# A change to a kernel

A Trainium2 kernel in Tile. Each change is traced through the code before it is run; then its result is given, and at the end why.

## The inputs

The reference program's inputs, by name, type and shape:

~~~text
x: float32 [64, 11, 11, 128]
L0_conv_in_proj_w: float32 [512, 128]
L0_conv_conv_w: float32 [256, 256, 3]
L0_conv_conv_b: float32 [256]
L0_conv_x_proj_w: float32 [2, 40, 121]
L0_conv_dt_proj_w: float32 [2, 121, 8]
L0_conv_dt_proj_b: float32 [2, 121]
L0_conv_A_logs: float32 [242, 16]
L0_conv_Ds: float32 [242]
L0_conv_norm_w: float32 [121]
L0_conv_norm_b: float32 [121]
L0_conv_out_proj_w: float32 [128, 256]
L0_ffn_gate_w: float32 [64, 128]
L0_ffn_gate_b: float32 [64]
L0_ffn_weight1: float32 [64, 129, 512]
L0_ffn_weight2: float32 [64, 513, 128]
L1_conv_in_proj_w: float32 [512, 128]
L1_conv_conv_w: float32 [256, 256, 3]
L1_conv_conv_b: float32 [256]
L1_conv_x_proj_w: float32 [2, 40, 121]
L1_conv_dt_proj_w: float32 [2, 121, 8]
L1_conv_dt_proj_b: float32 [2, 121]
L1_conv_A_logs: float32 [242, 16]
L1_conv_Ds: float32 [242]
L1_conv_norm_w: float32 [121]
L1_conv_norm_b: float32 [121]
L1_conv_out_proj_w: float32 [128, 256]
L1_ffn_W: float32 [128, 128]
L1_ffn_V: float32 [128, 128]
L1_ffn_gamma: float32 [128]
L1_ffn_beta: float32 [128]
L2_conv_in_proj_w: float32 [512, 128]
L2_conv_conv_w: float32 [256, 256, 3]
L2_conv_conv_b: float32 [256]
L2_conv_x_proj_w: float32 [2, 40, 121]
L2_conv_dt_proj_w: float32 [2, 121, 8]
L2_conv_dt_proj_b: float32 [2, 121]
L2_conv_A_logs: float32 [242, 16]
L2_conv_Ds: float32 [242]
L2_conv_norm_w: float32 [121]
L2_conv_norm_b: float32 [121]
L2_conv_out_proj_w: float32 [128, 256]
L2_ffn_W: float32 [128, 128]
L2_ffn_V: float32 [128, 128]
L2_ffn_gamma: float32 [128]
L2_ffn_beta: float32 [128]
L3_conv_in_proj_w: float32 [512, 128]
L3_conv_conv_w: float32 [256, 256, 3]
L3_conv_conv_b: float32 [256]
L3_conv_x_proj_w: float32 [2, 40, 121]
L3_conv_dt_proj_w: float32 [2, 121, 8]
L3_conv_dt_proj_b: float32 [2, 121]
L3_conv_A_logs: float32 [242, 16]
L3_conv_Ds: float32 [242]
L3_conv_norm_w: float32 [121]
L3_conv_norm_b: float32 [121]
L3_conv_out_proj_w: float32 [128, 256]
L3_ffn_sigma: float32 [16]
L3_ffn_phi: float32 [4096, 16]
L3_ffn_M_u: float32 [4, 3, 128, 128]
L3_ffn_M_phi_plus: float32 [4, 16, 128, 128]
L3_ffn_M_phi_minus: float32 [4, 16, 128, 128]
L3_ffn_log_weights: float32 [4]
L3_ffn_gumbel: float32 [4]
~~~

## The kernel

This version passes the check below. Parts that the changes do not touch are left out, as marked.

~~~python
from contextlib import ExitStack
import concourse.bass as bass
import concourse.tile as tile
from concourse import mybir
from concourse._compat import with_exitstack
from concourse.masks import make_identity
F32 = mybir.dt.float32
BF16 = mybir.dt.bfloat16
AF = mybir.ActivationFunctionType
ALU = mybir.AluOpType
AX = mybir.AxisListType
PSUM = bass.MemoryType.PSUM
# ... lines 13 to 15 left out
L = 256
# ... lines 17 to 19 left out
class Ctx:
    def __init__(self, tc, a, out, const, X, nb):
# ... lines 22 to 27 left out
        self.eps5 = const.tile([128, 1], F32, name="eps5")
        nc.vector.memset(self.eps5, 1e-5)
def bcast(ap, n):
    return ap.unsqueeze(2).to_broadcast([ap.shape[0], ap.shape[1], n])
def layer_norm(cx, pool, dst, src, eps):
    nc = cx.nc
    G = src.shape[1]
# ... lines 35 to 37 left out
    for i in range(G):
        nc.vector.bn_stats(st[:, i, :], src[:, i, :])
# ... lines 40 to 42 left out
    nc.scalar.activation(r[:, 0, :], r[:, 0, :], AF.Exp, scale=-0.5)
    nc.vector.scalar_tensor_tensor(r[:, 1, :], mv[:, :, 0], -1.0, r[:, 0, :], ALU.mult, ALU.mult)
    def apply():
        for i in range(G):
            nc.scalar.activation(
                dst[:, i, :], src[:, i, :], AF.Identity, bias=r[:, 1, i : i + 1], scale=r[:, 0, i : i + 1]
# ... lines 49 to 56 left out
CB = 8
# ... lines 58 to 63 left out
class Conv:
    def __init__(self, cx, l, src, dst):
        self.cx, self.nc, self.l, self.src, self.dst = cx, cx.nc, l, src, dst
        self.NC = cx.NB // CB
        self.plan = {}
    def weights(self, setup, fixed, ps):
        cx, nc, a = self.cx, self.nc, self.cx.a
        p = f"L{self.l}_conv_"
        def load(pool, name, shape, src):
            t = pool.tile(shape, F32, name=name)
            nc.sync.dma_start(t, src)
# ... lines 75 to 93 left out
    def made(self, setup, fixed, ps, in_x, conv_wT, x_dt, dt_wT):
        cx, nc, a = self.cx, self.nc, self.cx.a
        p = f"L{self.l}_conv_"
        af = self.A.rearrange("p k d -> p (k d)")
        nc.scalar.activation(af, af, AF.Exp)
# ... lines 99 to 105 left out
        for j in range(3):
# ... lines 107 to 109 left out
            nc.scalar.copy(self.w_conv[:, j, :], pw)
# ... lines 111 to 113 left out
        for k in range(2):
            pw = ps.tile([D, D], F32, name="pdt", tag="mm")
            nc.tensor.matmul(pw, x_dt[:, k, :], dt_wT[:, k, :], start=True, stop=True)
            nc.scalar.copy(self.w_dt[:D, k, :D], pw)
# ... lines 118 to 123 left out
    def buffers(self, fixed, work, ps_f, dram):
        cx, nc, NC = self.cx, self.nc, self.NC
        self.work = work
        self.H = [fixed.tile([128, 2 * L, 16], F32, name="H"), cx.HX.rearrange("p (a w) -> p a w", w=16)]
        self.spare = [x.rearrange("p a w -> p (a w)") for x in self.H]
# ... lines 129 to 131 left out
        self.Cz = [fixed.tile([128, 64, CB], F32, name=f"Cz{i}") for i in range(4)]
# ... lines 133 to 143 left out
    def rsqrt(self, r, mv, eps):
        self.nc.scalar.activation(r[:, 0, :], mv[:, :, 1], AF.Ln, bias=eps)
        self.nc.scalar.activation(r[:, 0, :], r[:, 0, :], AF.Exp, scale=-0.5)
    def shift(self, r, mv):
        self.nc.vector.scalar_tensor_tensor(r[:, 1, :], mv[:, :, 0], -1.0, r[:, 0, :], ALU.mult, ALU.mult)
    def lead(self, c):
# ... lines 150 to 152 left out
        def begin():
# ... lines 154 to 156 left out
            else:
                nc.sync.dma_start(s["x"], self.src(c * CB, CB))
# ... lines 159 to 176 left out
        def normal(b):
            x, r = s["x"], s["r"]
            for i in (b, b + 1):
                nc.scalar.activation(
                    x[:, i, :], s["in"][:, i, :], AF.Identity, bias=r[:, 1, i : i + 1], scale=r[:, 0, i : i + 1]
# ... lines 182 to 186 left out
        def turned(b):
            nc.scalar.copy(self.xnT[c % 2][:, b : b + 4, 1 : D + 1], s["pt"])
# ... lines 189 to 197 left out
        def convd(b):
            if c > 0:
                nc.scalar.copy(self.t[:D, b : b + 2, :], s["pc"])
# ... lines 201 to 222 left out
    def steps(self, c, k, start, apart, late):
        nc, work, out = self.nc, self.work, []
        alone = c == 0 and k == 0
        for b in range(0, CB, 2):
            s = {}
            tb = self.t[:, b : b + 2, :].rearrange("p b l -> p (b l)")
            def tile(n, b=b):
                if alone:
                    at = 1024 * b + 512 * ("relu", "abs", "w", "ln").index(n)
                    return self.spare[0][:, at : at + 512]
                tag, bufs = ("abs", 1) if n == "ln" else (n, 2 if n == "relu" else 1)
                return work.tile([128, 512], F32, name=n, tag=tag, bufs=bufs)
# ... lines 235 to 244 left out
            def e(s=s, tile=tile):
                nc.scalar.activation(s["p"], s["abs"], AF.Exp, scale=-1.0)
# ... lines 247 to 254 left out
            def less(s=s):
                nc.vector.scalar_tensor_tensor(s["p"], s["w"], -1.0, s["p"], ALU.add, ALU.subtract)
# ... lines 257 to 259 left out
            def first(s=s):
                s["d"] = work.tile([128, 3, 512], BF16, name="d", bufs=2)
                nc.scalar.copy(s["d"][:, 0, :], s["relu"])
# ... lines 263 to 265 left out
            def rest(s=s):
                less = nc.vector if alone else nc.gpsimd
                less.tensor_sub(s["relu"], s["relu"], s["d"][:, 0, :])
            def second(s=s):
                nc.scalar.copy(s["d"][:, 1, :], s["relu"])
# ... lines 271 to 278 left out
            at = start + b // 2 * apart
# ... lines 280 to 282 left out
            for i, f in ((late, u), (late + 1, rest), (late + 2.5, second), (2 * late + 2, third), (2 * late + 4, store)):
                out.append((at + i, f))
        return sorted(out, key=lambda x: x[0])
    def aside(self, c):
        nc, work, ops = self.nc, self.work, []
        s = {}
        for b in range(0, CB, 2):
# ... lines 290 to 293 left out
            def bcd(b=b):
                if b == 0:
                    s["bc"] = work.tile([4 * NS, 2, 512], F32, name="bc", tag="x", bufs=1)
                nc.scalar.copy(s["bc"][:, b // 2 % 2, :], s["pb"])
# ... lines 298 to 302 left out
        for b in range(0, CB, 2):
            def scaled(b=b):
                s["ps"] = self.ps.tile([128, 2, L], F32, name="ps", tag="mm")
                nc.scalar.activation(s["ps"], self.t[:, b : b + 2, :], AF.Copy, scale=self.Ds[:, 0:1])
            def skip(b=b):
                if b == 0:
                    s["s"] = work.tile([128, 2, 2, L], F32, name="s", tag="x", bufs=1)
                nc.vector.scalar_tensor_tensor(
                    s["s"][:, b // 2 % 2], self.t[:, b : b + 2, ::-1], self.Ds[:, 1:2], s["ps"], ALU.mult, ALU.add
# ... lines 312 to 316 left out
    def gate(self, c):
        nc, ops, s = self.nc, [], {}
        for h in range(2):
            for q in range(2):
# ... lines 321 to 329 left out
                def keep(h=h, q=q):
                    if h == 0 and q == 0:
                        self.g = self.work.tile([128, 2, CB * D], F32, name="g", bufs=1)
                    nc.scalar.copy(
# ... lines 334 to 340 left out
    def tail(self, c):
        nc, work, out = self.nc, self.work, []
        for q in range(2):
            cols = slice(4 * q * D, (4 * q + 4) * D)
            s = {}
            for h in range(2):
# ... lines 347 to 374 left out
                def scales2(s=s):
                    self.rsqrt(s["r"], s["mv"], self.cx.eps5)
                def scales3(s=s):
                    self.shift(s["r"], s["mv"])
                def normal(h=h, s=s, i0=0):
                    z, r = s["z", h], s["r"]
                    for i in (i0, i0 + 1):
                        nc.scalar.activation(
                            z[:, i, :], z[:, i, :], AF.Identity, bias=r[:, 1, i : i + 1], scale=r[:, 0, i : i + 1]
# ... lines 384 to 389 left out
            def xload(q=q, s=s):
                s["x"] = work.tile([D, 4, C], F32, name="xo", bufs=2)
                nc.sync.dma_start(s["x"], self.src(c * CB + 4 * q, 4))
            def proj(what, i, s=s, q=q):
                if i == 0:
                    s["po"] = self.ps.tile([D, 4, C], F32, name="po", tag="mm")
                for h in range(2):
# ... lines 397 to 400 left out
                    nc.tensor.matmul(s["po"][:, i, :], lhs, self.out_wT[:, h, :], start=(h == 0), stop=(h == 1))
            def add(j, s=s):
                nc.vector.scalar_tensor_tensor(
                    s["x"].rearrange("p b c -> p (b c)"),
                    s["po"].rearrange("p b c -> p (b c)"),
                    self.norm[:, j : j + 1],
                    s["x"].rearrange("p b c -> p (b c)"),
                    ALU.mult,
                    ALU.add,
# ... lines 410 to 413 left out
            out += [(g - 6, xload), (g + 4, lambda f=add: f(1)), (z + 4, lambda f=add: f(0)), (z + 5, store)]
# ... lines 415 to 417 left out
    def last(self, c):
        nc, H, D4 = self.nc, self.spare[0], 4 * D
        blocks = [(q, h) for h in range(2) for q in range(2)]
        s = {}
        for k, (q, h) in enumerate(blocks):
            s[q, h] = dict(
                y=H[:, 2048 + 512 * k : 2048 + 512 * k + D4],
                st=H[:, 4096 + 24 * k : 4120 + 24 * k].rearrange("p (i x) -> p i x", x=6),
                r=H[:, 4224 + 8 * k : 4232 + 8 * k].rearrange("p (x i) -> p x i", i=4),
                pk=self.da[(k + 1) % 4].rearrange("p j l -> p (j l)"),
            )
        ts = [H[:, 1024 * q : 1024 * q + 1024].rearrange("p (i l) -> p i l", l=L) for q in range(2)]
        xo, po = {}, {}
        def sides():
            for q in range(2):
                nc.sync.dma_start(ts[q], self.sD[c, :, 4 * q : 4 * q + 4, :])
            for q in range(2):
                xo[q] = self.work.tile([D, 4 * C], F32, name="xo", bufs=2)
                nc.sync.dma_start(xo[q].rearrange("p (b c) -> p b c", c=C), self.src(c * CB + 4 * q, 4))
# ... lines 437 to 439 left out
        def proj(q, z):
            for i in range(4):
                for h in range(2):
                    x = s[q, h]["y"][:, i * D : i * D + D] if z else self.g[:, h, (4 * q + i) * D : (4 * q + i + 1) * D]
                    nc.tensor.matmul(
                        po[q][:, i * C : i * C + C], x, self.out_wT[:, h, :], start=(h == 0), stop=(h == 1)
                    )
            j = 0 if z else 1
            nc.vector.scalar_tensor_tensor(xo[q], po[q], self.norm[:, j : j + 1], xo[q], ALU.mult, ALU.add)
        def ahead():
# ... lines 450 to 456 left out
            for q, pool, tag in ((0, self.ps, "mm"), (1, self.ps_d, "pd")):
                po[q] = pool.tile([D, 4 * C], F32, name="po", tag=tag)
                proj(q, False)
        def finish():
# ... lines 461 to 464 left out
            for k in range(6):
                if k < 4:
# ... lines 467 to 472 left out
                    self.rsqrt(b["r"], b["mv"], self.cx.eps5)
                if 0 < k < 5:
# ... lines 475 to 477 left out
                    for i in range(4):
                        z = b["z"][:, i, :]
                        nc.scalar.activation(
                            z, z, AF.Identity, bias=b["r"][:, 1, i : i + 1], scale=b["r"][:, 0, i : i + 1]
# ... lines 482 to 491 left out
    def load_r(self, m, q):
# ... lines 493 to 497 left out
        src = rows[840 * q : 840 * q + 120 * n].rearrange("(i r) l -> r i l", r=120)
        nc.sync.dma_start(R[:, :n, :], src)
# ... lines 500 to 508 left out
    def own_c(self, m, u):
        C = self.bc[m, "Cp"]
        C = C[:, L - 1 - 64 * u : (L - 65 - 64 * u if u < 3 else None) : -1] if m % 2 else C[:, 64 * u : 64 * u + 64]
        self.nc.gpsimd.tensor_mul(
            self.Cz[u],
# ... lines 514 to 547 left out
    def exps(self, g):
        m, p = divmod(g, PAIRS)
        for j in range(self.channels(p)):
            x = self.da[g % RING][:, j, 1:]
            d = 2 * p + j
            self.nc.scalar.activation(x, x, AF.Exp, scale=self.A[:, m % 2, d : d + 1])
    def scan(self, g):
# ... lines 555 to 559 left out
        self.nc.vector.tensor_tensor_scan(
            self.H[dq % 2][:, :n, p - DQ[dq][0]],
# ... lines 562 to 564 left out
            ALU.mult,
            ALU.add,
        )
    def by_c(self, m, dq, slot):
        w = DQ[dq][1]
        H = self.H[dq % 2].rearrange("p (j l) w -> p l j w", l=L)
        for q in range(4):
            place = 8 * slot + 2 * q
            if m % 2:
                l = L - 1 - place
                h = H[:, l : (l - 2 if l > 1 else None) : -1, :, :w]
            else:
                h = H[:, place : place + 2, :, :w]
            self.nc.tensor.matmul(
                self.yb[32 * q : 32 * q + 16, slot % 8, :, :, :w],
                self.Cz[slot // 8][:, place % 64 : place % 64 + 2, :].rearrange("p l b -> p (l b)"),
# ... lines 581 to 583 left out
                skip_group_check=True,
            )
    def keep_y(self, m, dq, part):
        nc = self.nc
        def put(dst, src):
            if m % 2:
                nc.vector.tensor_add(dst, dst, src)
            else:
                nc.scalar.copy(dst, src)
# ... lines 593 to 618 left out
    def run(self):
# ... lines 620 to 632 left out
        for c in range(NC):
            s = STEPS * c
            if c + 1 < NC:
                begin, norms, convs = self.lead(c + 1)
                self.at(s - 7 if c else 19, begin)
                a, b, e, apart, late, f = (24, 42, 66, 8.3, 2, 101) if c == 0 else (0, 16, 48, 11.6, 6, 95)
                self.lay(norms, s + a, s + a + 16)
                self.lay(convs, s + b, s + e)
                self.lay_at(self.steps(c + 1, 0, s + e + 1, apart, late))
                self.lay_at(self.steps(c + 1, 1, s + f, (139 - f) / 4 if c == 0 else 11.6, late))
# ... lines 643 to 703 left out
def conv_part(cx, v):
    tc, l = cx.tc, v.l
    with ExitStack() as ctx:
        enter = ctx.enter_context
        enter(tc.manual_schedule())
        fixed = enter(tc.tile_pool(name=f"cf{l}", bufs=1))
        dram = enter(tc.tile_pool(name=f"cd{l}", bufs=1, space=DRAM))
        v.ps = enter(tc.tile_pool(name=f"cp{l}", bufs=1, space=PSUM))
# ... lines 712 to 717 left out
def moe_layer(cx, l, load):
# ... lines 719 to 721 left out
    EG = 4
    with ExitStack() as ctx:
        enter = ctx.enter_context
        keep = enter(tc.tile_pool(name=f"mk{l}", bufs=1))
        wload = enter(tc.tile_pool(name=f"mw{l}", bufs=4))
        work = enter(tc.tile_pool(name=f"mx{l}", bufs=2))
        dram = enter(tc.tile_pool(name=f"md{l}", bufs=1, space=DRAM))
        ps = enter(tc.tile_pool(name=f"mp{l}", bufs=4, space=PSUM))
        ps2 = enter(tc.tile_pool(name=f"mq{l}", bufs=2, space=PSUM))
# ... lines 731 to 746 left out
        def stats(g):
            s[g]["xn"] = work.tile([D, GB, C], F32, name="xn", bufs=4)
            s[g]["apply"] = layer_norm(cx, work, s[g]["xn"], X[:, GB * g : GB * g + GB, :], cx.eps5)
        def turn(g):
            s[g]["xT"] = []
            for h in range(2):
# ... lines 753 to 756 left out
                nc.scalar.copy(s[g]["xT"][h], pt)
# ... lines 758 to 763 left out
        def exps(g):
# ... lines 765 to 768 left out
            nc.scalar.activation(pr, pr, AF.Exp)
# ... lines 770 to 790 left out
        def pool(g):
# ... lines 792 to 797 left out
            nc.scalar.copy(pooled[:, :, GB * g : GB * g + GB].rearrange("c e b -> c b e"), pq)
# ... lines 799 to 816 left out
        for e0 in range(0, E, EG):
# ... lines 818 to 822 left out
            po = ps2.tile([NB, EG, C], F32, name="po")
            for i0 in range(0, EG, 2):
# ... lines 825 to 837 left out
                for i in range(2):
                    for q in range(4):
                        nc.tensor.matmul(
                            po[:, i0 + i, :], hid[:, i * 4 + q, :], w2g[:, i0 + i, q, :], start=(q == 0), stop=(q == 3)
                        )
            og = work.tile([NB, EG, C], F32, name="og")
            nc.vector.tensor_copy(og, po)
# ... lines 845 to 864 left out
def scale_weights(cx, l, keep):
# ... lines 866 to 874 left out
    nc.scalar.activation(sw, sw, AF.Exp)
# ... lines 876 to 884 left out
    for i in range(1, 4):
        nc.vector.tensor_scalar(left, seen, -1.0, 1.0, ALU.mult, ALU.add)
# ... lines 887 to 891 left out
NZ = [t1 for _, t1 in BANDS[:3]]
R0 = (0, NZ[0], NZ[0] + NZ[1], NZ[0] + NZ[1] + NZ[2])
def stu_filters(cx, l, keep):
# ... lines 895 to 919 left out
    W = cx.W
    for z in range(3):
        nc.vector.tensor_scalar_mul(W[:, R0[z] : R0[z] + NZ[z]], F[:, : NZ[z]], ws[:, z : z + 1])
    return sw
def rnn_layer(cx, l, load):
# ... lines 925 to 927 left out
    with ExitStack() as ctx:
        enter = ctx.enter_context
        keep = enter(tc.tile_pool(name=f"rk{l}", bufs=1))
        work = enter(tc.tile_pool(name=f"rx{l}", bufs=2))
        ps = enter(tc.tile_pool(name=f"rp{l}", bufs=4, space=PSUM))
# ... lines 933 to 944 left out
        def norm(b0):
            xn = work.tile([D, GB, C], F32, name="xn", bufs=3)
            layer_norm(cx, work, xn, X[:, b0 : b0 + GB, :], cx.eps5)()
# ... lines 948 to 952 left out
        for b0 in range(0, NB, GB):
# ... lines 954 to 960 left out
            for b in range(0, GB, 4):
# ... lines 962 to 965 left out
                nc.scalar.copy(xT[-1], pt)
# ... lines 967 to 976 left out
        nc.scalar.activation(sc[:, 0:1], mv[:, 1:2], AF.Sqrt, bias=cx.eps5)
# ... lines 978 to 983 left out
        for t0 in range(0, D, TS):
            n = min(TS, D - t0)
            nc.vector.tensor_scalar(
                wx[:, t0 : t0 + n, :], wx[:, t0 : t0 + n, :], sc[:, 0:1], sc[:, 1:2], ALU.mult, ALU.add
            )
            pst = ps_s.tile([C, TS, NB], F32, name="pst")
            nc.tensor.matmul(
                pst[:, :n, :], ident, wx[:, t0 : t0 + n, :], start=True, stop=False, skip_group_check=True
            )
            for j in range(n):
                t = t0 + j
                if t > 0:
                    nc.tensor.matmul(
                        pst[:, j, :], VT, ys[:, t - 1, :], start=False, stop=(j == n - 1), skip_group_check=True
# ... lines 998 to 1005 left out
def stu_layer(cx, l, load):
# ... lines 1007 to 1013 left out
    with ExitStack() as ctx:
        enter = ctx.enter_context
        keep = enter(tc.tile_pool(name=f"sk{l}", bufs=1))
        work = enter(tc.tile_pool(name=f"sx{l}", bufs=2))
        ps = enter(tc.tile_pool(name=f"sp{l}", bufs=3, space=PSUM))
# ... lines 1019 to 1027 left out
        for f in range(0, 16, 8):
            pf = ps.tile([D, 8, N3], F32, name="pf", tag="mm")
            nc.tensor.matmul(pf, turned, ahead[:, f : f + 8, T3:], start=True, stop=True)
            nc.scalar.copy(filt[:, f : f + 8, :], pf)
# ... lines 1032 to 1044 left out
        for i in range(4):
# ... lines 1046 to 1049 left out
            else:
                nc.vector.scalar_tensor_tensor(MU[:, z], MU[:, z], sw[:, i : i + 1], MU[:, z + 1], ALU.mult, ALU.add)
# ... lines 1052 to 1055 left out
        def leave(dst, src):
            nonlocal turn
            turn += 1
            if turn % 2:
                nc.vector.tensor_copy(dst, src)
            else:
                nc.scalar.copy(dst, src)
        def turned_in(b0):
            u = work.tile([D, GB, C], F32, name="u", bufs=3)
            layer_norm(cx, work, u, X[:, b0 : b0 + GB, :], cx.eps5)()
# ... lines 1066 to 1071 left out
        def matrices(i):
            for c0 in range(CC * i, min(CC * i + CC, C * C), CC // 5):
# ... lines 1074 to 1077 left out
                pa = ps.tile([R0[3], CC // 5], F32, name="pa", tag="mm")
                nc.tensor.matmul(pa[:, :n], cx.W, m[:, :n], start=True, stop=True)
                ka = work.tile([R0[3], CC // 5], F32, name="ka")
                leave(ka[:, :n], pa[:, :n])
                nc.sync.dma_start(cx.KD[:, cols], ka[:, :n])
# ... lines 1083 to 1112 left out
        for z in (2, 1, 0):
            t0, t1 = BANDS[z]
            n = t1 - t0
            per = min(512 // n, NB)
            out = ps_a.tile([C, 4, 512], F32, name="out")
            for k0 in range(0, NZ[z], KL):
                kn = min(KL, NZ[z] - k0)
                K = work.tile([C, KL, C], F32, name="K", bufs=3)
                r0 = R0[z] + k0
                nc.sync.dma_start(K[:, :kn, :], cx.KD[r0 : r0 + kn].rearrange("r (d e) -> d r e", e=C))
                if k0 == 0:
                    nc.vector.tensor_add(K[:, :3, :], K[:, :3, :], MU[:, z])
                for k in range(k0, k0 + kn):
                    s0 = max(t0, k)
                    for i in range(-(-NB // per)):
                        b0, bn = i * per, min(per, NB - i * per)
                        nc.tensor.matmul(
                            out[:, i, : bn * n].rearrange("p (b t) -> p b t", t=n)[:, :, s0 - t0 :],
                            K[:, k - k0, :],
                            uT[:, b0 : b0 + bn, s0 - k : t1 - k],
                            start=(k == 0),
                            stop=(k == NZ[z] - 1),
                            skip_group_check=True,
                        )
            for i in range(-(-NB // per)):
                b0, bn = i * per, min(per, NB - i * per)
                leave(oT[:, b0 : b0 + bn, t0:t1], out[:, i, : bn * n].rearrange("p (b t) -> p b t", t=n))
        for b0 in range(0, end, GB):
            turned_out(b0)
        last_band(end, u)
        turned_out(end)
FFN = (moe_layer, rnn_layer, rnn_layer, stu_layer)
@with_exitstack
def metaformer_kernel(ctx: ExitStack, tc: tile.TileContext, a: dict, out: bass.AP):
    nc = tc.nc
    x = a["x"]
    NB = x.shape[0]
    const = ctx.enter_context(tc.tile_pool(name="const", bufs=1))
    cx = Ctx(tc, a, out, const, None, NB)
    xr = x.rearrange("b h w c -> (h w) b c")
    outr = out.rearrange("b h w c -> (h w) b c")
    dram = ctx.enter_context(tc.tile_pool(name="between", bufs=1, space=DRAM))
    mid = [dram.tile([D, NB, C], F32, name=f"mid{i}") for i in range(7)]
    GB = min(8, NB)
    def part(t):
        return lambda b, n: t[:, b : b + n, :]
    def mixer(l):
        v = Conv(cx, l, part(xr if l == 0 else mid[2 * l - 1]), part(mid[2 * l]))
        kept, passing = ExitStack(), ExitStack()
        pool = kept.enter_context(tc.tile_pool(name=f"cw{l}", bufs=1))
        setup = passing.enter_context(tc.tile_pool(name=f"cs{l}", bufs=1))
        ps = passing.enter_context(tc.tile_pool(name=f"cv{l}", bufs=1, space=PSUM))
        return v, kept, passing, lambda: v.weights(setup, pool, ps)
    hold = ctx.enter_context(tc.tile_pool(name="hold", bufs=1))
    cx.HX = hold.tile([128, NB * C], F32, name="HX")
    cx.X = cx.HX[:D].rearrange("p (b c) -> p b c", c=C)
    cx.W = const.tile([128, R0[3]], F32, name="W")
    cx.KD = dram.tile([R0[3], C * C], F32, name="KD")
    v, kept, passing, weights = mixer(0)
    weights()()
    passing.close()
    for l in range(4):
        conv_part(cx, v)
        kept.close()
        if l < 3:
            v, kept, passing, weights = mixer(l + 1)
        dst = outr if l == 3 else mid[2 * l + 1]
        FFN[l](cx, l, weights if l < 3 else lambda: None)
        for b0 in range(0, NB, GB):
            nc.sync.dma_start(dst[:, b0 : b0 + GB, :], cx.X[:, b0 : b0 + GB, :])
        if l < 3:
            passing.close()
    bursts(cx)
def bursts(cx):
    tc, nc = cx.tc, cx.nc
    M = cx.a["L3_ffn_M"]
    with ExitStack() as ctx:
        enter = ctx.enter_context
        enter(tc.manual_schedule())
        keep = enter(tc.tile_pool(name="bk", bufs=1))
        ps = enter(tc.tile_pool(name="bp", bufs=1, space=PSUM))
# ... lines 1194 to 1205 stand in the diff
        wide = 128 * 256
        def apart():
            nc.vector.memset(W, 0.0)
# ... lines 1209 to 1269 stand in the diff
                )
# ... lines 1271 to 1294 stand in the diff
    r = {"x": v["x"]}
    for l in range(4):
        p = f"L{l}_conv_"
        w = v[p + "in_proj_w"]
        r[p + "in_x"] = w[:L]
        r[p + "in_zT"] = w[L:].T
        r[p + "conv_wT"] = v[p + "conv_w"].transpose(2, 1, 0)
        r[p + "conv_b"] = v[p + "conv_b"].reshape(1, L)
        r[p + "x_dt"] = v[p + "x_proj_w"][:, :8].transpose(1, 0, 2)
        r[p + "x_bc"] = v[p + "x_proj_w"][:, 8:].transpose(2, 0, 1).reshape(D, 4 * NS)
        r[p + "dt_wT"] = v[p + "dt_proj_w"].transpose(2, 0, 1)
        r[p + "dt_b"] = v[p + "dt_proj_b"]
        r[p + "A_logs"] = v[p + "A_logs"].reshape(2, D, NS).transpose(0, 2, 1)
        r[p + "Ds"] = v[p + "Ds"].reshape(2, D).T
        r[p + "norm"] = np.stack([v[p + "norm_w"], v[p + "norm_b"]], axis=1)
        r[p + "out_wT"] = v[p + "out_proj_w"].T
    r["L0_ffn_gate_wT"] = v["L0_ffn_gate_w"].T
    r["L0_ffn_gate_b"] = v["L0_ffn_gate_b"].reshape(E, 1)
    r["L0_ffn_weight1"] = v["L0_ffn_weight1"]
    r["L0_ffn_weight2"] = v["L0_ffn_weight2"]
    r["L0_ffn_b1"] = v["L0_ffn_weight1"][:, C].reshape(E, 4, 128).transpose(2, 0, 1)
    for l in (1, 2):
        p = f"L{l}_ffn_"
        r[p + "WT"] = v[p + "W"].T
        r[p + "VT"] = v[p + "V"].T
        r[p + "gamma_beta"] = np.stack([v[p + "gamma"], v[p + "beta"]], axis=1)
    r["L3_ffn_phi"] = np.concatenate([np.zeros((16, D - 1), np.float32), v["L3_ffn_phi"][:D].T], axis=1)
    r["L3_ffn_sigma"] = v["L3_ffn_sigma"].reshape(1, 16)
    r["L3_ffn_log_weights"] = v["L3_ffn_log_weights"].reshape(1, 4)
    r["L3_ffn_gumbel"] = v["L3_ffn_gumbel"].reshape(1, 4)
    M = np.concatenate([v["L3_ffn_M_phi_plus"], v["L3_ffn_M_phi_minus"]], axis=1)
    r["L3_ffn_M"] = M.reshape(4 * 32, C * C)
    r["L3_ffn_M_u"] = v["L3_ffn_M_u"]
    sign = np.where(np.arange(D) % 2 == 0, 1.0, -1.0).astype(np.float32)
    r["sgn"] = np.stack([sign, -sign], axis=1)
    return {k: np.ascontiguousarray(x) for k, x in r.items()}
def kernel(**inputs):
    import concourse.bacc as bacc
    from concourse.bass_utils import run_bass_kernel_spmd
    arrays = laid_out(inputs)
    nc = bacc.Bacc("TRN2", target_bir_lowering=False, num_devices=1)
    aps = {
        k: nc.dram_tensor(f"in_{k}_dram", x.shape, mybir.dt.from_np(x.dtype), kind="ExternalInput").ap()
        for k, x in arrays.items()
    }
    out = nc.dram_tensor("out_0_dram", arrays["x"].shape, F32, kind="ExternalOutput").ap()
    with tile.TileContext(nc) as tc:
        metaformer_kernel(tc, aps, out)
    r = run_bass_kernel_spmd(nc, [{f"in_{k}_dram": x for k, x in arrays.items()}], core_ids=[0])
    return r.results[0]["out_0_dram"]
~~~

## The check

Each version is built for the chip and then run in the instruction-level simulator with its race detector on. The run must end, and the outputs must be finite and agree with the reference within bounds. A version can fail by a data race, a semaphore race, a deadlock, NaN or inf, wrong values, a read of memory that it has not written, or a refusal by the build. The simulator fills memory that was never written with NaN and refuses most reads of bytes that still belong to an earlier tile. Tile gives a tile its slot at its first write; tiles of one tag take their slots in the order in which the code first writes them, while other ready work may be reordered; a deadlock over slots is found when the kernel is built. The race detector takes semaphore waits and drains, with what follows from them, as order. Queue order serves between TensorE's matmuls and transposes, except in the row-tile case below; on another engine it does not order a compute instruction's write after an earlier compute instruction's read, whatever the distance. It also counts as data races, when nothing orders them, two engines on one PSUM bank and 32-partition quadrant, reads included; two matmuls from different row tiles of one tiling mode into one bank and quadrant; and two Pool instructions in which different Q7 cores both read or both write the same 16 partitions, the cores being counted from each operand's start partition. A wait on an engine's compute instruction covers its earlier compute instructions. Most reads of SBUF or PSUM bytes last written under another tensor's name are refused, padding included.

## Change 1, to the kernel above

~~~diff
--- before.py
+++ after.py
@@ -1194,12 +1194,11 @@
         W = keep.tile([128, 8, 1024], F32, name="W8")
         H = cx.HX.rearrange("p (a w) -> p a w", w=16)
         Cz = keep.tile([128, 64, 8], F32, name="Cb")
-        src = keep.tile([128, 8, 256], F32, name="Sb")
+        late = keep.tile([128, 4096], F32, name="late")
         rest = [keep.tile([128, 512], F32, name=f"rest{i}") for i in range(2)]
         po = [ps.tile([128, 512], F32, name=f"po{i}") for i in range(4)]
         nc.vector.memset(cx.HX, 0.0)
         nc.vector.memset(Cz, 0.0)
-        nc.vector.memset(src, 0.0)
         for x in rest + po:
             nc.vector.memset(x, 0.0)
         flat = lambda offset, ap: bass.AP(tensor=M.tensor, offset=M.offset + offset, ap=ap)
@@ -1209,61 +1208,47 @@
         N = 24
         apart()
         for i in range(N):
+            nc.sync.dma_start(W[:, i % 8], flat(1024 * i, [[122880, 16], [16384, 8], [1, 1024]]))
+        apart()
+        for i in range(4 * N):
+            w = W.rearrange("p a (d l) -> p (a d) l", l=256)
+            nc.sync.dma_start(w[:, i % 32], flat(256 * i, [[0, 16], [wide, 8], [1, 256]]))
+        apart()
+        for i in range(N):
+            for b in (0, 4, 1, 5, 2, 6, 3, 7):
+                nc.sync.dma_start(W[b : b + 121 : 8, i % 8], flat(wide * b + 1024 * i, [[0, 16], [1, 1024]]))
+        apart()
+        for i in range(N // 2):
+            for b in (0, 4, 1, 5, 2, 6, 3, 7):
+                w = W.rearrange("p (a two) x -> p a (two x)", two=2)
+                nc.sync.dma_start(w[b : b + 121 : 8, i % 4], flat(wide * b + 2048 * i, [[0, 16], [1, 2048]]))
+        apart()
+        for i in range(N // 2):
+            for b in (0, 1, 4, 5, 2, 3, 6, 7):
+                w = W.rearrange("p (a two) x -> p a (two x)", two=2)
+                nc.sync.dma_start(w[16 * b : 16 * b + 16, i % 4], flat(wide * b + 2048 * i, [[0, 16], [1, 2048]]))
+        apart()
+        for i in range(N):
+            nc.sync.dma_start(W[:, i % 8], flat(1024 * i, [[32768, 32], [0, 4], [1, 1024]]))
+        apart()
+        nc.sync.dma_start(late[:4], flat(0, [[16384, 4], [1, 4096]]))
+        nc.sync.dma_start(late[:12], flat(0, [[16384, 12], [1, 4096]]))
+        for i in range(N):
             nc.sync.dma_start(W[:, i % 8], flat(1024 * i, [[0, 16], [wide, 8], [1, 1024]]))
         apart()
         for i in range(N):
-            nc.sync.dma_start(W[:, i % 8], flat(1024 * i, [[wide, 16], [0, 8], [1, 1024]]))
+            for h in range(2):
+                (nc.sync if h else nc.scalar).dma_start(
+                    W[64 * h : 64 * h + 64, i % 8], flat(1024 * i, [[0, 16], [wide, 4], [1, 1024]])
+                )
         apart()
-        for i in range(N):
-            nc.sync.dma_start(W[:, i % 8], flat(1024 * (i % 16), [[16384, 128], [1, 1024]]))
-        apart()
-        for i in range(N):
-            nc.sync.dma_start(W[:, i % 8], flat(1024 * i, [[0, 16], [wide + 1024, 8], [1, 1024]]))
-        apart()
-        for i in range(N):
-            nc.sync.dma_start(W[:, i % 8], flat(8192 * i, [[0, 16], [1024, 8], [1, 1024]]))
-        apart()
-        for i in range(N):
-            nc.sync.dma_start(W[:, i % 8, :512], flat(512 * i, [[0, 16], [wide, 8], [1, 512]]))
-        apart()
-        for i in range(N):
-            (nc.sync if i % 2 else nc.scalar).dma_start(W[:, i % 8], flat(1024 * i, [[0, 16], [wide, 8], [1, 1024]]))
-        apart()
-        for i in range(N // 2):
-            w = W[:, 2 * (i % 4) : 2 * (i % 4) + 2].rearrange("p a x -> p (a x)")
-            nc.sync.dma_start(w, flat(2048 * i, [[0, 16], [wide, 8], [1, 2048]]))
-        apart()
-        for i in range(N):
-            nc.sync.dma_start(W[:, i % 8], flat(1024 * i, [[0, 16], [wide, 8], [1, 1024]]))
-            nc.sync.dma_start(src[:, i % 8], flat(256 * i, [[16384, 128], [1, 256]]))
-        apart()
+        Hc = cx.HX
         for i in range(96):
             for q in range(4):
                 nc.tensor.matmul(
-                    po[0][32 * q : 32 * q + 16, 64 * (i % 8) : 64 * (i % 8) + 64],
-                    Cz[:, 2 * (i % 32) : 2 * (i % 32) + 2, :].rearrange("p l b -> p (l b)"),
-                    H[:, 8 * (i % 32) + 2 * q : 8 * (i % 32) + 2 * q + 4],
-                    start=True,
-                    stop=True,
-                    skip_group_check=True,
-                )
-        Hw = cx.HX.rearrange("p (l w) -> p l w", w=32)
-        for i in range(96):
-            for q in range(4):
-                nc.tensor.matmul(
-                    po[1][32 * q : 32 * q + 32, 8 * (i % 64) : 8 * (i % 64) + 8],
-                    Hw[:, 64 * q + i % 64],
+                    po[0][32 * q : 32 * q + 32, 8 * (i % 64) : 8 * (i % 64) + 8],
+                    Hc[:, 64 * q + i % 64 :: 256],
                     Cz[:, i % 64],
-                    start=True,
-                    stop=True,
-                    skip_group_check=True,
-                )
-        for i in range(96):
-            for q in range(2):
-                nc.tensor.matmul(
-                    po[2][64 * q : 64 * q + 64, 64 * (i % 8) : 64 * (i % 8) + 64],
-                    Cz[:, 8 * (i % 8) : 8 * (i % 8) + 8, :].rearrange("p l b -> p (l b)"),
-                    H[:, 8 * (i % 32) + 4 * q : 8 * (i % 32) + 4 * q + 4],
                     start=True,
                     stop=True,
                     skip_group_check=True,
@@ -1271,24 +1256,27 @@
         for i in range(96):
             for q in range(4):
                 nc.tensor.matmul(
-                    po[3][32 * q : 32 * q + 32, 32 * (i % 16) : 32 * (i % 16) + 32],
-                    Cz[:, 4 * (i % 16) : 4 * (i % 16) + 4, :].rearrange("p l b -> p (l b)"),
-                    H[:, 8 * (i % 32) + 2 * q : 8 * (i % 32) + 2 * q + 2],
+                    po[1][32 * q : 32 * q + 32, 16 * (i % 32) : 16 * (i % 32) + 16],
+                    Hc[:, 64 * q + i % 64 :: 256],
+                    Cz[:, 2 * (i % 32) : 2 * (i % 32) + 2].rearrange("p l b -> p (l b)"),
                     start=True,
                     stop=True,
                     skip_group_check=True,
                 )
         for i in range(8):
-            nc.vector.tensor_tensor_scan(H[:, :512, i], po[3], rest[0], 0.0, ALU.mult, ALU.add)
+            nc.vector.tensor_tensor_scan(Hc[:, 512 * i : 512 * i + 512], po[2], rest[0], 0.0, ALU.mult, ALU.add)
+        for i in range(8):
+            nc.vector.tensor_tensor_scan(Hc[:, i::16], po[2], rest[0], 0.0, ALU.mult, ALU.add)
         for i in range(4):
+            nc.scalar.activation(po[3], po[2], AF.Exp, scale=1.5)
+            nc.scalar.activation(po[3], po[2], AF.Exp, scale=cx.eps5)
+            nc.scalar.activation(rest[1], po[2], AF.Exp, scale=cx.eps5)
+        for i in range(2):
             nc.vector.tensor_copy(rest[i % 2], po[i])
-            nc.scalar.copy(rest[i % 2], po[i])
-            nc.scalar.activation(po[i], rest[i % 2], AF.Copy)
-        for i in range(4):
-            nc.vector.tensor_sub(rest[0], rest[0], rest[1])
-            nc.vector.tensor_add(rest[0], rest[0], po[i])
-            nc.gpsimd.tensor_sub(rest[1], rest[1], rest[0])
-        nc.sync.dma_start(cx.KD[:, :512], rest[1][: R0[3]])
+            nc.vector.tensor_add(rest[0], rest[0], rest[1])
+        nc.vector.tensor_add(rest[0], rest[0], po[3])
+        nc.vector.tensor_add(rest[0][:12], rest[0][:12], late[:12, :512])
+        nc.sync.dma_start(cx.KD[:, :512], rest[0][: R0[3]])
 def laid_out(inputs):
     import numpy as np
     v = {k: np.asarray(x) for k, x in inputs.items()}
~~~

### Trace

1. The diff, hunk by hunk.
Hunk 1, at 1194: `src` "Sb" [128, 8, 256] goes, with its memset. `late` [128, 4096] F32 comes in pool `bk`, with no memset.
Hunk 2, DMA part: bursts of new shapes into `W` on the sync queue, one burst shared with the scalar queue, and two DMAs into `late`.
Hunk 2, matmul part: `po[0]` is now written from `Hc = cx.HX`, step 256; the old groups for po[1] and po[2] go.
Hunk 3: a matmul group for `po[1]`, two scan loops into `Hc` reading `po[2]`, Exp activations into `po[3]` and `rest[1]`, then a sum on `rest[0]` stored to `cx.KD[:, :512]`.

2. Does any line still name `src`? Lines 1206 to 1208 hold only `wide` and `apart`, whose body is `nc.vector.memset(W, 0.0)`. Every old use of `src` is among the removed lines. `H` stays defined and unused, which is harmless.

3. Space: `Sb` gave back 8 KiB per partition and `late` takes 16 KiB. Pool `bk` then holds 32 + 2 + 16 + 4 = 54 KiB and HX holds 32 KiB. The layer pools are closed by this point, since `kept.close()` and `passing.close()` have run. The total is far below the 208 KiB limit.

4. Source bounds. M is laid out as `reshape(4 * 32, C * C)`, and the old row step 16384 over 128 rows gives C = 128 and 2097152 elements.
First burst, i = 23: 23552 + 15·122880 + 7·16384 + 1023 = 1982463, inside.
Second, i = 95: 24320 + 7·32768 + 255 = 253951.
Third, b = 7, i = 23: 229376 + 23552 + 1023 = 253951.
Fourth and fifth, i = 11: 229376 + 22528 + 2047 = 253951.
Sixth: 31·32768 + 23552 + 1023 = 1040383.
`late`: 11·16384 + 4095 = 184319.
All lie inside.

5. Destination shapes. `w[:, i % 32]` is [128, 256] out of 8·4 = 32 blocks, against 16·8·256 source elements.
`W[b : b + 121 : 8, i % 8]` with b = 0 names 0, 8, ..., 120, and with b = 7 names 7, ..., 127 with stop 128; both are 16 partitions against `[[0, 16], [1, 1024]]`.
The paired view has 4 blocks of 2048, used with `i % 4`.
The 32·4 and 16·4 sources give 128 and 64 rows. Counts match.

6. Is a partition step of 8 legal? For compute engines dim 0 must step one row, but these are DMAs. The Trainium skill's DMA page says the DGE takes the partition from dim 0 only, and faults later dims that step partitions; here the step of 8 sits in dim 0 and the later dim runs along the row. The zero steps are on the source side, where that page allows a repeat. Descriptor counts are far below 65,535. No rule is broken.

7. Can two writes to W cross? In burst three, trip i = 0 writes slot 0 through eight disjoint partition sets, and trip 8 writes slot 0 again. Those are writes after writes on one tile, and Tile's access history inserts the semaphore waits. In the split burst, h = 0 writes 0 to 63 from scalar and h = 1 writes 64 to 127 from sync, so they are disjoint; trip 8 waits for trip 0. Each `apart()` memset waits for the DMAs before it, and each next burst waits for the memset. The program order is acyclic, so no wait points forward.

8. `late`: the first DMA writes partitions 0 to 3, the second 0 to 11, and the overlap of the two is ordered by the same tracking. Its only read is `late[:12, :512]`, within 12 × 4096 written elements, under its own name. The unwritten rows 12 to 127 are never read. Closed by `late[:12], flat(0, [[16384, 12], [1, 4096]])`.

9. Matmuls. HX is `NB * C` wide; `self.H` pairs it with [128, 512, 16], and the removed `Hw` used row 255 of width 32, so 8192 columns.
`Hc[:, 64 * q + i % 64 :: 256]`: start 0 gives 0, 256, ..., 7936, 32 columns; start 255 gives 255 up to 8191, also 32.
The output has 32 partitions starting at 32q and 8 columns, from 8·0 to 8·63 + 8 = 512; `Cz[:, i % 64]` is [128, 8].
Trip 64 rewrites columns 0 to 7.
In the second group 16·31 + 16 = 512 and `Cz[:, 62:64]` flattens to 16 columns.
Each output lies within one bank.

10. Could the four column tiles clash? Each contracts all 128 rows, so there are no separate row tiles, and q selects its own quadrant. Each matmul has `start=True`, and nothing accumulates across them, so clearing the written bits of a bank and quadrant loses no sum. HX and Cz are zero from the memsets, so the results are 0. The HX memset waits for the final store out of `cx.X`, a tracked read of that tile, so the output is not disturbed.

11. Scans: `Hc[:, 512 * i : 512 * i + 512]` ends at 4096, and `Hc[:, i::16]` has 512 elements. One input is PSUM `po[2]`, the other is `rest[0]`; both are zeroed and full width. A VectorE instruction may take one PSUM tensor input, which holds. Writes to Hc come after PE reads of it, tracked as a write after a read.

12. Does ScalarE reading `po[2]` meet the scans on one bank? The Trainium skill's PSUM page counts read against read as a collision. Tile serializes any same-bank pair of two engines within a tensor, reads included, so the first Exp waits for the scans on `po[2]`. `po[3]` was last touched by the vector memset, and the first activation waits for it. Later, `tensor_add(rest[0], rest[0], po[3])` waits for the last Exp.

13. Is `scale=cx.eps5` a legal operand? It is [128, 1] F32 in SBUF, set to 1e-5 in `Ctx`, and the ScalarE page allows a per-partition pointer for scale. The kernel passes the same whole tile as `bias` and sliced columns as `scale`. How the builder treats a whole tile in `scale` is not printed, so a little doubt remains. The values are exp(0) = 1.

14. The tail, by numbers: `rest[0]` = 0, plus `rest[1]` = 1; then `rest[1]` takes `po[1]` = 0, and the sum stays 1; plus `po[3]` gives 2; the first 12 rows gain finite M entries. `rest[1]` written by ScalarE and then read and overwritten by VectorE is tracked. The two SBUF operands of the 12-row add start in partition 0. KD was allocated R0[3] rows by 16384, and the store matches [R0[3], 512]. KD's former readers precede it, and no output depends on it.

15. Weighing: no certain fault appears. The riskiest new access is ScalarE's read of `po[2]` beside the VectorE scans, closed by Tile's same-bank serialization; the riskiest operand is the whole tile in `nc.scalar.activation(po[3], po[2], AF.Exp, scale=cx.eps5)`, where a refusal by the build is the main remaining way to fail, ahead of a refusal of the stepped partition slice. The real output is stored before `bursts` and should be unchanged. The forecast is that the version passes.

Verdict before the run: it passes the check (chance of passing: 84 in 100).

### Result

The version passed the check. It also gave the right result on a Trainium2 chip.

## Why change 1 passed

A near version was refused by the build:

~~~text
ValueError: I-83652 (InstTensorTensor): ins[0], tensor 'po2_82247', is in PSUM, which the Pool engine (nc.gpsimd) cannot read or write, and the compiler refuses it. Issue this instruction on nc.vector or nc.scalar, or give it a tensor in SBUF
  line 1336, in kernel: metaformer_kernel(tc, aps, out)
  line 1185, in metaformer_kernel: bursts(cx)
  line 1271, in bursts: nc.gpsimd.tensor_mul(rest[0], po[2], rest[1])
~~~

From that version to this one:

~~~diff
--- before.py
+++ after.py
@@ -1269,10 +1269,4 @@
             nc.vector.tensor_tensor_scan(Hc[:, i::16], po[2], rest[0], 0.0, ALU.mult, ALU.add)
         for i in range(4):
-            nc.gpsimd.tensor_mul(rest[0], po[2], rest[1])
-        for i in range(4):
-            nc.gpsimd.tensor_mul(rest[0], po[2], rest[1])
-        for i in range(4):
-            nc.gpsimd.tensor_mul(po[3], rest[0], rest[1])
-        for i in range(4):
             nc.scalar.activation(po[3], po[2], AF.Exp, scale=1.5)
             nc.scalar.activation(po[3], po[2], AF.Exp, scale=cx.eps5)
~~~

The tail of `bursts` is where this most easily breaks: it handles PSUM tiles with several engines. `po` comes from `ps`, opened with `space=PSUM`. In the passing version only VectorE, ScalarE and TensorE touch those tiles: `nc.vector.tensor_tensor_scan(...)` reads `po[2]`, `nc.scalar.activation(po[3], po[2], AF.Exp, scale=1.5)` reads `po[2]` and writes `po[3]`, and `nc.vector.tensor_add(rest[0], rest[0], po[3])` reads `po[3]`. Both non-matmul engines may access PSUM.

The near version placed `nc.gpsimd.tensor_mul(rest[0], po[2], rest[1])` before those activations. Its build stopped at I-83652: `ins[0]`, tensor `po2_82247`, is in PSUM, which the Pool engine cannot read or write. The deciding rule comes from the message, and the skill's PSUM page states the same. The loop writing `po[3]` from `nc.gpsimd` breaks that rule on its output; no message reached it (not run). The version-to-version diff only removes those three loops.

The new code's initialisation also holds: `for x in rest + po:` zeroes the tiles before the scans and activations, so they read written zeros, and Exp gives 1.

The trace in hindsight. The forecast was right. Steps 11, 12 and 14 decided it: they place every reader of `po[2]` and `po[3]` on VectorE or ScalarE. None asks whether a Pool instruction touches PSUM, which is what broke the near version. Recounted: bounds 1982463, 253951, 1040383 and 184319; pool sum 54 KiB; 32 columns per strided slice; final 2 before the `late` rows are added. The pass settles step 13's doubt over the whole tile as `scale`, and the build's acceptance of the partition step of 8 in steps 6 and 15. Steps 7, 10 and 12 lean on Tile's tracking as described, not on a printed wait.

To carry over. When a timing block adds or moves elementwise instructions on tiles of a PSUM pool, check the engine of each one for every input and output: VectorE and ScalarE may access PSUM, `nc.gpsimd` may not.
